# A change to a kernel

A Trainium2 kernel in raw Bass. Each change is traced through the code before it is run; then its result is given, and at the end why.

## The inputs

From the reference program:

~~~python
kernel_name = 'mk_xattn_seq_d2_seqx_r4_954af4'
~~~

The reference program's inputs, by name, type and shape:

~~~text
x: float32 [16, 256, 512]
ctx_2048: float32 [16, 256, 512]
mask_1x1xSxS2_fc1: float32 [1, 1, 256, 256]
mask_Bx1xSxS2_ff1: float32 [16, 1, 256, 256]
L0_xattn_ln1_s: float32 [512]
L0_xattn_ln1_b: float32 [512]
L0_xattn_w_qkv: float32 [512, 1536]
L0_xattn_b_qkv: float32 [1536]
L0_xattn_w_ao: float32 [512, 512]
L0_xattn_b_ao: float32 [512]
L0_xattn_ln2_s: float32 [512]
L0_xattn_ln2_b: float32 [512]
L0_xattn_w_q: float32 [512, 512]
L0_xattn_b_q: float32 [512]
L0_xattn_w_kv: float32 [512, 1024]
L0_xattn_b_kv: float32 [1024]
L0_xattn_w_co: float32 [512, 512]
L0_xattn_b_co: float32 [512]
L0_xattn_ln3_s: float32 [512]
L0_xattn_ln3_b: float32 [512]
L0_xattn_w1: float32 [512, 2048]
L0_xattn_b1: float32 [2048]
L0_xattn_w2: float32 [2048, 512]
L0_xattn_b2: float32 [512]
L1_xattn_ln1_w: float32 [512]
L1_xattn_ln1_b: float32 [512]
L1_xattn_ln2_w: float32 [512]
L1_xattn_ln2_b: float32 [512]
L1_xattn_maa_x: float32 [512]
L1_xattn_maa_w: float32 [512]
L1_xattn_maa_k: float32 [512]
L1_xattn_maa_v: float32 [512]
L1_xattn_maa_r: float32 [512]
L1_xattn_maa_g: float32 [512]
L1_xattn_maa_w1: float32 [512, 160]
L1_xattn_maa_w2: float32 [5, 32, 512]
L1_xattn_time_decay: float32 [512]
L1_xattn_decay_w1: float32 [512, 64]
L1_xattn_decay_w2: float32 [64, 512]
L1_xattn_faaaa: float32 [32, 16, 1]
L1_xattn_Wr: float32 [512, 512]
L1_xattn_Wk: float32 [512, 512]
L1_xattn_Wv: float32 [512, 512]
L1_xattn_Wg: float32 [512, 512]
L1_xattn_Wo: float32 [512, 512]
L1_xattn_gn_w: float32 [512]
L1_xattn_gn_b: float32 [512]
L1_xattn_fmaa_k: float32 [512]
L1_xattn_fmaa_r: float32 [512]
L1_xattn_fWk: float32 [512, 512]
L1_xattn_fWr: float32 [512, 512]
L1_xattn_fWv: float32 [512, 512]
~~~

## The kernel

This version passes the check below. Parts that the changes do not touch are left out, as marked.

~~~python
from contextlib import ExitStack
import concourse.bass as bass
import numpy as np
from concourse import mybir
F32 = mybir.dt.float32
F32R = mybir.dt.float32r
ALU = mybir.AluOpType
ACT = mybir.ActivationFunctionType
AX = mybir.AxisListType.X
P = 128
B, T, C = 16, 256, 512
KC = C // P
TC = T // P
# ... lines 14 to 17 left out
RH, RS = 32, 16
# ... lines 19 to 33 left out
class Units:
# ... lines 35 to 39 left out
        for name, _, reader in uses:
# ... lines 41 to 44 left out
    def emptied(self, it, name):
        per = self.per[self.reader(name)]
        return it * per + (per + self.order[name])
    def emptied_last(self, it, name):
        return it * self.per[self.reader(name)] + self.order[name]
    def reader(self, name):
# ... lines 51 to 53 left out
    def before(self, it, name):
        here = self.at[name]
        same = [u for u in self.uses if u[1] == self.unit(name)]
        k = same.index(self.uses[here])
        last = same[k - 1]
        per = self.per[last[2]]
        return last[2], it * per + (self.order[last[0]] + (per if k else 0))
def col(cols, name, c):
    return cols[:, COL_AT[name] + c:COL_AT[name] + c + 1]
def layernorm_stats(nc, x, stats, mv, ve):
    for tc in range(TC):
        nc.vector.bn_stats(stats[:, tc, :], x[:, tc, :])
    nc.vector.drain()
    for tc in range(TC):
        nc.vector.bn_aggr(mv[:, tc, :], stats[:, tc, :])
    nc.vector.drain()
    return nc.vector.tensor_scalar(ve[:, :], mv[:, :, 1], EPS, None, ALU.add)
def layernorm_apply(nc, x, mv, rstd, xhat):
    for tc in range(TC):
        last = nc.vector.tensor_scalar(xhat[:, tc, :], x[:, tc, :], mv[:, tc, 0:1], rstd[:, tc:tc + 1],
                                       ALU.subtract, ALU.mult)
    return last
def attention_phase(nc, d, w, dsem, cross):
# ... lines 77 to 79 left out
    LT = 3
    FILLS = {0: ["k2", "ctx2"], 1: ["q3"], 2: ["k3"], 4: ["ctx3"], 5: ["v0"],
             6: ["v1"] + (["encT0", "encT1"] if cross else []), 7: ["lnT0", "lnT1", "out0"], 8: ["out1", "ctx0"], 9: ["q0"],
             10: ["k0"], 11: ["q1"], 12: ["k1", "ctx1"], 15: ["q2"]}
    PART = {"attn": ("k2", "q3", "k3", "v0", "v1", "ctx0", "ctx1"), "lag": ("ctx2", "ctx3", "out0", "out1"),
            "front": ("encT0", "encT1", "lnT0", "lnT1", "q0", "k0", "q1", "k1", "q2")}
    PART_OF = {name: part for part, names in PART.items() for name in names}
    SHIFT = {"attn": 0, "lag": -1, "front": 1}
    units = Units([(name, i % 4, "act" if name in ("lnT0", "lnT1") else "dve")
                   for i, name in enumerate(name for n in range(NH) for name in FILLS.get(n, []))])
    with ExitStack() as ctx:
        def sb(name, *shape, dtype=F32):
            return ctx.enter_context(nc.sbuf_tensor(tag + name, list(shape), dtype))
        def split(name, *shape):
            return sb(name + "_high", *shape, dtype=F32R), sb(name + "_low", *shape, dtype=F32R)
        def sem(name):
            return ctx.enter_context(nc.semaphore(tag + name))
        x_in = sb("x_in", P, TC, C)
# ... lines 98 to 109 left out
        weights = {n: split("w_" + n, P, KC, C) for n in ("q", "k", "v", "o")}
# ... lines 111 to 121 left out
        mv = sb("mv", P, TC, 2)
# ... lines 123 to 128 left out
        row_loaded, x_loaded, xb_loaded = sem("row_loaded"), sem("x_loaded"), sem("xb_loaded")
        enc_loaded, mask_loaded, out_stored = sem("enc_loaded"), sem("mask_loaded"), sem("out_stored")
        mask_released = sem("mask_released")
        filled = sem("filled")
        emptied = {"act": sem("emptied_act"), "dve": sem("emptied_dve")}
        stats_ready, rstd_ready, xhat_ready = sem("stats_ready"), sem("rstd_ready"), sem("xhat_ready")
# ... lines 135 to 162 left out
        def iterations(engine, body):
            body(-1, ("front",))
            body(0, ("attn", "front"))
            with engine.Fori(1, B - 1) as k:
                body(k, ("attn", "lag", "front"))
            body(B - 1, ("attn", "lag"))
            body(B, ("lag",))
        with nc.Block() as block:
# ... lines 171 to 238 left out
            def _(pool):
# ... lines 240 to 242 left out
                def body(k, parts):
                    for n in range(NH):
                        if n == 1 and "lag" in parts:
                            pool.wait_ge(xb_loaded, 16 * k)
                            nc.gpsimd.tensor_tensor(xb[:, :, :], xb[:, :, :],
                                                    row_out[:, :].unsqueeze(1).to_broadcast([P, TC, C]),
                                                    ALU.add).then_inc(xb_ready, 1)
                        kk, h = behind(k, n, 1)
                        if ("lag" if n < 1 else "attn") in parts:
                            pool.wait_ge(rsum_ready, head(kk, h))
                            nc.gpsimd.tensor_tensor(prob[:, h % 4, :, :], prob[:, h % 4, :, :],
                                                    rsums[:, h, :].unsqueeze(2).to_broadcast([P, TC, T]),
                                                    ALU.mult).then_inc(prob_ready, 1)
                        if n == 5 and "front" in parts:
                            pool.wait_ge(stats_ready, k + 2)
                            nc.gpsimd.tensor_tensor(rstd[:, :], ve[:, :], w["neghalf"][:, :],
                                                    ALU.pow).then_inc(rstd_ready, 1)
                iterations(pool, body)
            @block.scalar
            def _(act):
# ... lines 263 to 294 left out
                def body(k, parts):
                    for n in range(NH):
                        if "attn" in parts:
                            act.wait_ge(t_ready, head(k, n))
                            for tc in range(TC):
                                op = nc.scalar.activation(prob[:, n % 4, tc, :], t[:, n % 2, tc, :], ACT.Exp,
                                                          bias=tmin[:, n, tc:tc + 1], scale=-1.0,
                                                          accum_out=psums[:, n, tc:tc + 1])
                            op.then_inc(exp_done, 1)
                        kk, h = behind(k, n, LT)
                        if ("lag" if n < LT else "attn") in parts:
                            act.wait_ge(pt_filled, head(kk, h))
                            g = h // HPC
                            if not first(kk) or g >= 2:
                                act.wait_ge(pv_done, kk * (NH // HPC) + (g - 1))
                            nc.scalar.copy(probT[:, h % (2 * HPC), :, :], ps_t[:, h % 2, :, :]).then_inc(pt_copied, 1)
                        for name in FILLS.get(n, []):
                            if name not in SPLIT and units.reader(name) == "dve":
                                continue
                            if PART_OF[name] in parts:
                                move(k, name)
                            else:
                                nc.scalar.drain()
                                act.sem_inc(high_ready if name in SPLIT else emptied["act"], 1)
                iterations(act, body)
            @block.vector
            def _(dve):
# ... lines 322 to 377 left out
                def body(k, parts):
                    if cross and "attn" in parts:
                        take_mask(k)
                    for n in range(NH):
# ... lines 382 to 394 left out
                        kk, h = behind(k, n, 1)
# ... lines 396 to 410 left out
            def _(pe):
# ... lines 412 to 419 left out
                def fill(k, name):
# ... lines 421 to 423 left out
                    if what in ("encT", "lnT"):
# ... lines 425 to 428 left out
                        src = x_in if what == "lnT" else enc
# ... lines 430 to 450 left out
                    else:
                        kk = k + SHIFT[PART_OF[name]]
# ... lines 453 to 466 left out
                def body(k, parts):
                    for n in range(NH):
                        if "attn" in parts:
                            m, g = n // HPC, n % HPC
                            if m % 2 == 0:
                                pe.wait_ge(stacked[g], 16 * 3 * (k * 2 + (m // 2 + 1)))
                            if not first(k) or n >= 2:
                                pe.wait_ge(s_read, head(k, n - 2))
                            for tc in range(TC):
                                op = nc.tensor.matmul(ps_s[:, n % 2, tc, :], stack[:, 0, g, m, tc * P:(tc + 1) * P],
                                                      stack[:, 1, g, m, :], start=True, stop=True)
                            op.then_inc(s_filled, 1)
                        kk, h = behind(k, n, LT)
                        if ("lag" if n < LT else "attn") in parts:
                            pe.wait_ge(prob_ready, head(kk, h))
                            if not first(kk) or h >= 2:
                                pe.wait_ge(pt_copied, head(kk, h - 2))
                            for kc in range(TC):
                                for tc in range(TC):
                                    op = nc.tensor.transpose(ps_t[:, h % 2, kc, tc * P:(tc + 1) * P],
                                                             prob[:, h % 4, tc, kc * P:(kc + 1) * P], w["ident"][:, :])
                            op.then_inc(pt_filled, 1)
                        for name in FILLS.get(n, []):
                            reader, value = units.before(k + 1, name)
                            pe.wait_ge(emptied[reader], value)
                            if PART_OF[name] in parts:
                                fill(k, name)
                            else:
                                nc.tensor.drain()
                                pe.sem_inc(filled, 1)
                iterations(pe, body)
def phase_b(nc, d, w, dsem):
    with ExitStack() as ctx:
        def sb(name, *shape):
            return ctx.enter_context(nc.sbuf_tensor("b_" + name, list(shape), F32))
        def sem(name):
            return ctx.enter_context(nc.semaphore("b_" + name))
        units = Units([("lnT0", 0, "act"), ("lnT1", 1, "act")] +
                      [(f"up{i}", (i + 2) % 6, "act") for i in range(FC // 2)] +
                      [("down0", 6, "dve"), ("down1", 7, "dve")])
        NU = FC // 2
        x_in = sb("x_in", P, TC, C)
        xb = sb("xb", P, TC, C)
        x4 = sb("x4", P, TC, C)
        xhat = sb("xhat", P, TC, C)
# ... lines 512 to 516 left out
        mv = sb("mv", P, TC, 2)
# ... lines 518 to 521 left out
        row_loaded, x_loaded, x4_stored = sem("row_loaded"), sem("x_loaded"), sem("x4_stored")
        filled = sem("filled")
        emptied = {"act": sem("emptied_act"), "dve": sem("emptied_dve")}
        stats_ready, rstd_ready, xhat_ready = sem("stats_ready"), sem("rstd_ready"), sem("xhat_ready")
# ... lines 526 to 529 left out
        with nc.Block() as block:
# ... lines 531 to 549 left out
            def _(pool):
                pool.wait_ge(row_loaded, 16)
                def inverse_deviation(k):
                    pool.wait_ge(stats_ready, k)
                    nc.gpsimd.tensor_tensor(rstd[:, :], ve[:, :], w["neghalf"][:, :], ALU.pow).then_inc(rstd_ready, 1)
# ... lines 555 to 634 left out
            def _(pe):
                def unit(it, name):
                    reader, value = units.before(it, name)
# ... lines 638 to 665 left out
                            op = nc.tensor.matmul(u, act2[:, m, tc * P:(tc + 1) * P], w["w2"][:, m, :],
                                                  start=(m == 0), stop=(m == FC - 1))
                        op.then_inc(filled, 1)
# ... lines 669 to 678 stand in the diff
    units = Units([(name, i % 2, reader) for i, (name, reader) in enumerate(order)])
    STEP_OF = {name: n for n in FILLS for name, _ in FILLS[n]}
    with ExitStack() as ctx:
        def sb(name, *shape, dtype=F32):
            return ctx.enter_context(nc.sbuf_tensor("c_" + name, list(shape), dtype))
        def sem(name):
            return ctx.enter_context(nc.semaphore("c_" + name))
        state1 = sb("state1", P, KC)
        xaT = sb("xaT", P, KC, T + 1)
        sx = sb("sx", P, KC, T)
        xmix = sb("xmix", P, 2, KC, T)
        x_in = xmix[:, 0, :, :].rearrange("p (t a) n -> p t (a n)", t=TC)
# ... lines 691 to 694 left out
        vh, vl = sb("vh", P, 2, KC, T, dtype=F32R), sb("vl", P, 2, KC, T, dtype=F32R)
        bonusT = sb("bonusT", P, 2, KC, T)
        g2T = sb("g2T", P, 2, KC, T)
        s0 = sb("s0", P, 2, KC, RS)
        S = sb("S", P, 2, KC, T)
        zh, zl = sb("zh", P, 2, KC, T, dtype=F32R), sb("zl", P, 2, KC, T, dtype=F32R)
        ba, bb, bc = sb("ba", P, KC, T), sb("bb", P, KC, T), sb("bc", P, KC, T)
# ... lines 702 to 709 stand in the diff
        norm = {n: (sb(n + "_stats", P, TC, 6), sb(n + "_mv", P, TC, 2), sb(n + "_ve", P, TC), sb(n + "_rstd", P, TC))
                for n in ("ln1", "ln2")}
        NG = TC * RH
        gmean, gvar, grstd, gtmp = sb("gmean", P, NG), sb("gvar", P, NG), sb("grstd", P, NG), sb("gtmp", P, NG)
        spread, gather = sb("spread", P, RS, P, dtype=F32R), sb("gather", P, P + RS - 1, dtype=F32R)
        w = {**w, **{n: sb(n, P, KC, C) for n in LATE_C}}
        acc = ctx.enter_context(nc.psum_tensor("c_acc", [P, KC, T], F32))
# ... lines 717 to 720 left out
        x_loaded, x5_loaded, s0_loaded, out_stored = sem("x_loaded"), sem("x5_loaded"), sem("s0_loaded"), sem("out_stored")
        filled = sem("filled")
        emptied = {"act": sem("emptied_act"), "dve": sem("emptied_dve")}
        stats_ready = {n: sem(n + "_stats_ready") for n in norm}
        rstd_ready = {n: sem(n + "_rstd_ready") for n in norm}
        xhat_ready = {n: sem(n + "_xhat_ready") for n in norm}
        shift_ready, xj_ready, ruk_ready, vh_ready = sem("shift_ready"), sem("xj_ready"), sem("ruk_ready"), sem("vh_ready")
# ... lines 728 to 730 left out
        summed, acc_read = sem("summed"), sem("acc_read")
        yc_ready, sq_ready, gvar_ready, gdev_ready, zn_ready = (
            sem("yc_ready"), sem("sq_ready"), sem("gvar_ready"), sem("gdev_ready"), sem("zn_ready"))
# ... lines 734 to 736 left out
        def channels(name):
            return ps[:, units.unit(name), :].rearrange("p (c n) -> p c n", c=KC)
# ... lines 739 to 743 left out
            return [x[:, 2 * i:2 * i + 2, :].rearrange("p c n -> p (c n)") for i in range(2)]
        def step(k, n):
            return k * RS + (n + 1)
# ... lines 747 to 757 stand in the diff
            @block.sync
            def _(sp):
                sp.sem_inc(out_stored, 16)
                def load_front(s):
                    sp.dma_start(x_in[:, :, :], x_d[s]).then_inc(x_loaded, 16)
                    sp.dma_start(state1[:, :], d["state_cols"][s][:, 1, :]).then_inc(x_loaded, 16)
                def load_s0(s, par):
                    sp.dma_start(s0[:, par, :, :], d["s0"][s]).then_inc(s0_loaded, 16)
                load_front(0)
                load_s0(0, 0)
                sp.dma_start(xcT[:, 0, 0:P + RS - 1], d["gather"]).then_inc(spread_loaded, 16)
# ... lines 769 to 772 left out
                def body(k, parts, par):
                    if "back" in parts:
                        sp.wait_ge(out_stored, 16 * k)
                        sp.dma_start(x5[:, :, :], x_d[k - 1]).then_inc(x5_loaded, 16)
                        sp.dma_start(state0[:, :], d["state_cols"][k - 1][:, 0, :]).then_inc(x5_loaded, 16)
# ... lines 778 to 798 stand in the diff
                nc.gpsimd.memset(tT[:, :, :], 0.0)
                nc.gpsimd.memset(wT[:, :, :, 0:1], 0.0).then_inc(zeros_ready, 1)
                def inverse_deviation(name, count):
                    _, _, ve, rstd = norm[name]
# ... lines 803 to 812 stand in the diff
                                                    ALU.mult).then_inc(z_ready, 1)
                        if "front" in parts:
                            for i, name in enumerate(MIX):
                                if STEP_OF["m" + name] == n:
                                    pool.wait_ge(emptied["dve"], units.emptied(k + 1, "m" + name))
                                    xj = xmix[:, (i + 1) % 2, :, :]
                                    nc.gpsimd.tensor_tensor(xj, xj, xaT[:, :, 1:T + 1], ALU.add).then_inc(xj_ready, 1)
                        if n == STEP_OF["o"] and "back" in parts:
                            inverse_deviation("ln2", k)
                iterations(pool, body)
            @block.scalar
            def _(act):
                act.wait_ge(zeros_ready, 1)
                act.sem_inc(emptied["act"], units.per["act"])
# ... lines 827 to 829 left out
                nc.scalar.copy(gather[:, :], xcT[:, 0, 0:P + RS - 1]).then_inc(spread_ready, 1)
# ... lines 831 to 836 left out
                def move(k, name, par):
                    other = 1 - par
# ... lines 839 to 855 left out
                    elif name == "dec1":
                        act.wait_ge(filled, units.filled(k + 1, name))
                        nc.scalar.activation(decT[:, :], channels(name)[0:DD, 0, :], ACT.Tanh).then_inc(emptied["act"], 1)
                    elif name == "dec2":
                        if not (isinstance(k, int) and k < 1):
                            act.wait_ge(scanned, k * RS)
# ... lines 862 to 865 left out
                        nc.scalar.drain()
                        nc.scalar.activation(wT[:, other, :, 1:T], wT[:, other, :, 1:T], ACT.Exp,
                                             scale=-1.0).then_inc(emptied["act"], 1)
                    elif name == "k":
                        act.wait_ge(filled, units.filled(k + 1, name))
                        nc.scalar.copy(kT[:, other, :, :], channels(name)).then_inc(emptied["act"], 1)
                    elif name == "r":
                        if not (isinstance(k, int) and k < 1):
                            act.wait_ge(z_ready, k * RS)
                        act.wait_ge(filled, units.filled(k + 1, name))
                        nc.scalar.copy(rT[:, other, :, :], channels(name)).then_inc(emptied["act"], 1)
                    elif name == "bonus":
                        act.wait_ge(filled, units.filled(k + 1, name))
                        nc.scalar.copy(bonusT[:, other, :, :], channels(name)).then_inc(emptied["act"], 1)
                    elif name == "v":
                        act.wait_ge(filled, units.filled(k + 1, name))
                        nc.scalar.copy(vh[:, other, :, :], channels(name)).then_inc(vh_ready, 1)
                    elif name == "y":
                        act.wait_ge(yc_ready, k)
                        nc.scalar.activation(sq[:, :, :], yc[:, :, :], ACT.Square).then_inc(sq_ready, 1)
                    elif name == "zT":
                        act.wait_ge(filled, units.filled(k + 1, name))
                        for c in range(KC):
                            op = nc.scalar.activation(zT[:, c, :], channels(name)[:, c, :], ACT.Identity,
                                                      bias=col(w["cols"], "gn_b", c), scale=col(w["cols"], "gn_w", c))
                        op.then_inc(emptied["act"], 1)
                    elif name == "xcT":
                        act.wait_ge(x5_loaded, 32 * k)
                        act.wait_ge(filled, units.filled(k + 1, name))
                        shifted(name, xcT, state0, "rln2_w", "rln2_b").then_inc(emptied["act"], 1)
                    elif name == "kk":
                        act.wait_ge(filled, units.filled(k + 1, name))
                        nc.scalar.activation(kkT[:, :, :], channels(name), ACT.Relu).then_inc(emptied["act"], 1)
                        nc.scalar.drain()
                        nc.scalar.activation(kkT[:, :, :], kkT[:, :, :], ACT.Square).then_inc(kk_ready, 1)
# ... lines 901 to 903 left out
                def body(k, parts, par):
                    for n in range(STEPS):
                        if n < RS and "wkv" in parts:
                            if n == 0:
                                act.wait_ge(s0_loaded, 16 * k + 16)
                            if not first(k) or n >= 2:
                                act.wait_ge(zl_ready, step(k, n - 2))
                            nc.scalar.copy(S[:, n % 2, :, 0], s0[:, par, :, n]).then_inc(a0_ready, 1)
                        if 1 <= n <= RS and "wkv" in parts:
                            act.wait_ge(z_ready, step(k, n - 1))
                            if not first(k) or n >= 3:
                                act.wait_ge(summed, step(k, n - 3))
                            nc.scalar.copy(zh[:, (n - 1) % 2, :, :], S[:, (n - 1) % 2, :, :]).then_inc(zh_ready, 1)
                        if n == 2 and "back" in parts:
                            act.wait_ge(gvar_ready, k)
                            nc.scalar.activation(grstd[:, :], gvar[:, :], ACT.Sqrt).then_inc(gdev_ready, 1)
                        for name, reader in FILLS.get(n, []):
                            if PART_OF.get(name, "front") in parts:
                                move(k, name, par)
                            elif reader == "act":
                                nc.scalar.drain()
                                act.sem_inc(emptied["act"], 1)
                iterations(act, body)
            @block.vector
            def _(dve):
                dve.sem_inc(emptied["dve"], units.per["dve"])
                dve.sem_inc(g_used, 1)
# ... lines 931 to 934 left out
                def shift(src, dst, mixes):
                    nc.vector.tensor_tensor(dst[:, :, :], src[:, :, 0:T], src[:, :, 1:T + 1], ALU.subtract)
                    nc.vector.drain()
                    for x, mix, ready in mixes:
                        for c in range(KC):
                            op = nc.vector.scalar_tensor_tensor(x[:, c, :], dst[:, c, :], col(w["cols"], mix, c),
                                                                src[:, c, 1:T + 1], ALU.mult, ALU.add)
                        op.then_inc(ready, 1)
                def mix(k, name):
                    dve.wait_ge(filled, units.filled(k + 1, "m" + name))
                    for c in range(KC):
                        op = nc.vector.scalar_tensor_tensor(xmix[:, (MIX.index(name) + 1) % 2, c, :],
                                                            channels("m" + name)[:, c, :],
# ... lines 948 to 954 stand in the diff
                        shift(xaT, sx, [(xmix[:, 0, :, :], "maa_x", shift_ready)])
                    for name in MIX:
                        if n == STEP_OF["m" + name]:
                            mix(k, name)
                    if n == STEP_OF["r"]:
                        dve.wait_ge(emptied["act"], units.emptied(k + 1, "r"))
                        for c in range(KC):
                            op = nc.vector.scalar_tensor_tensor(bonusT[:, other, c, :], rT[:, other, c, :],
                                                                col(w["cols"], "faaaa", c), kT[:, other, c, :],
                                                                ALU.mult, ALU.mult)
                        op.then_inc(ruk_ready, 1)
                    if n == STEP_OF["v"]:
                        dve.wait_ge(vh_ready, k + 2)
                        dve.wait_ge(emptied["act"], units.emptied(k + 1, "bonus"))
                        nc.vector.tensor_tensor(vl[:, other, :, :], channels("v"), vh[:, other, :, :], ALU.subtract)
                        nc.vector.tensor_tensor(bonusT[:, other, :, :], channels("v"), bonusT[:, other, :, :],
                                                ALU.mult)
                        nc.vector.drain()
                        dve.sem_inc(emptied["dve"], 1)
                def back(k, n, other):
                    ln2 = norm["ln2"]
                    if n == 0:
                        dve.wait_ge(filled, units.filled(k + 1, "y"))
                        nc.vector.reduce_sum(gmean[:, :], groups(tokens("y")), axis=AX)
                        nc.vector.drain()
                        nc.vector.tensor_scalar(gmean[:, :], gmean[:, :], 1.0 / RS, None, ALU.mult)
                        nc.vector.drain()
                        nc.vector.tensor_tensor(groups(by_token(yc)), groups(tokens("y")), over_group(gmean),
                                                ALU.subtract)
                        nc.vector.drain()
                        dve.sem_inc(emptied["dve"], 1)
                        dve.sem_inc(yc_ready, 1)
                    if n == 1:
                        dve.wait_ge(sq_ready, k)
                        nc.vector.reduce_sum(gvar[:, :], groups(by_token(sq)), axis=AX)
                        nc.vector.drain()
                        nc.vector.tensor_scalar(gvar[:, :], gvar[:, :], 1.0 / RS, EPS, ALU.mult,
                                                ALU.add).then_inc(gvar_ready, 1)
                    if n == 3:
                        dve.wait_ge(gdev_ready, k)
                        nc.vector.reciprocal(grstd[:, :], grstd[:, :])
                        nc.vector.drain()
# ... lines 997 to 1006 left out
                    if n == STEP_OF["zT"]:
                        dve.wait_ge(emptied["act"], units.emptied(k + 1, "zT"))
                        nc.vector.tensor_tensor(zT[:, :, :], zT[:, :, :], g2T[:, other, :, :], ALU.mult).then_inc(g_used, 1)
                    if n == STEP_OF["o"]:
                        dve.wait_ge(x5_loaded, 32 * k)
                        dve.wait_ge(filled, units.filled(k + 1, "o"))
                        nc.vector.scalar_tensor_tensor(x5[:, :, :], tokens("o"), 0.5, x5[:, :, :], ALU.mult,
                                                       ALU.add).then_inc(emptied["dve"], 1)
                        nc.vector.drain()
                        layernorm_stats(nc, x5, *ln2[:3]).then_inc(stats_ready["ln2"], 1)
                    if n == STEP_OF["o"] + 1:
                        dve.wait_ge(rstd_ready["ln2"], k)
                        layernorm_apply(nc, x5, ln2[1], ln2[3], by_token(xhat)).then_inc(xhat_ready["ln2"], 1)
                    if n == STEP_OF["xcT"]:
                        dve.wait_ge(emptied["act"], units.emptied(k + 1, "xcT"))
                        shift(xcT, sxc, [(xk2, "fmaa_k", shift2_ready), (xr2, "fmaa_r", shift2_ready)])
                    if n == STEP_OF["kv"]:
                        dve.wait_ge(emptied["act"], units.emptied(k + 1, "rr"))
                        dve.wait_ge(filled, units.filled(k + 1, "kv"))
                        nc.vector.scalar_tensor_tensor(by_token(gated), by_token(rrt), 1.0, tokens("kv"), ALU.add,
                                                       ALU.mult).then_inc(emptied["dve"], 1)
# ... lines 1028 to 1049 stand in the diff
                                dve.wait_ge(zl_ready, step(k, n - 2))
                            nc.vector.tensor_tensor(S[:, n % 2, :, 1:T], kT[:, par, :, 0:T - 1], vb[:, :, 0:T - 1],
                                                    ALU.mult).then_inc(a_ready, 1)
                            nc.vector.drain()
                            dve.wait_ge(a0_ready, step(k, n))
                            nc.vector.tensor_tensor_scan(flat(S[:, n % 2, :, :]), flat(wT[:, par, :, :]),
                                                         flat(S[:, n % 2, :, :]), 0.0, ALU.mult,
                                                         ALU.add).then_inc(scanned, 1)
                        if 1 <= n <= RS and "wkv" in parts:
                            dve.wait_ge(zh_ready, step(k, n - 1))
# ... lines 1060 to 1066 stand in the diff
                        if "front" in parts:
                            front(k, n, other)
                        if "back" in parts:
                            back(k, n, other)
                        for name, reader in FILLS.get(n, []):
                            if reader == "dve" and PART_OF.get(name, "front") not in parts:
                                nc.vector.drain()
                                dve.sem_inc(emptied["dve"], 1)
                iterations(dve, body)
            @block.tensor
            def _(pe):
                pe.wait_ge(dsem["c"], 16 * len(WEIGHTS_C))
                pe.wait_ge(zeros_ready, 1)
                def to_channel_layout(name, src):
                    for c in range(KC):
                        for tc in range(TC):
# ... lines 1083 to 1108 stand in the diff
                    elif name == "t":
                        pe.wait_ge(shift_ready, k + 2)
                        for n0, n in ((0, P), (P, DM)):
                            for c in range(KC):
                                op = nc.tensor.matmul(u[0:n, n0 // P, :], w["maa_w1"][:, c, n0:n0 + n],
                                                      xmix[:, 0, c, :], start=(c == 0), stop=(c == KC - 1))
# ... lines 1115 to 1121 left out
                    elif name == "dec1":
                        pe.wait_ge(xj_ready, NMIX * k + (NMIX + 1))
                        for c in range(KC):
                            op = nc.tensor.matmul(u[0:DD, 0, :], w["decay_w1"][:, c, :], xmix[:, 1, c, :],
                                                  start=(c == 0), stop=(c == KC - 1))
                    elif name == "dec2":
                        pe.wait_ge(emptied["act"], units.emptied(k + 1, "dec1"))
                        for c in range(KC):
# ... lines 1130 to 1140 stand in the diff
                            op = nc.tensor.matmul(to, w["same_head"][:, :], src, start=True, stop=True)
                    elif name == "y":
                        pe.wait_ge(acc_read, k)
                        for tc in range(TC):
                            for c in range(KC):
                                op = nc.tensor.transpose(tokens(name)[:, tc, c * P:(c + 1) * P],
                                                         yT[:, c, tc * P:(tc + 1) * P], w["ident"][:, :])
                    elif name == "zT":
                        pe.wait_ge(zn_ready, k)
                        op = to_channel_layout(name, by_token(yc))
# ... lines 1151 to 1170 stand in the diff
                            if n == 0:
                                pe.wait_ge(spread_ready, 2)
                                pe.wait_ge(emptied["dve"], units.emptied_last(k + 1, "v"))
                            if not first(k) or n >= 1:
                                pe.wait_ge(a_ready, step(k, n - 1))
                            for to, high, low in zip(halves(vb), halves(vh[:, par, :, :]), halves(vl[:, par, :, :])):
                                nc.tensor.matmul(to, spread[:, n, :], high, start=True, stop=False)
                                op = nc.tensor.matmul(to, spread[:, n, :], low, start=False, stop=True)
                            op.then_inc(vb_filled, 1)
                        j = n - 2
                        if j >= 0 and "wkv" in parts:
                            pe.wait_ge(zl_ready, step(k, j))
                            if j == 0 and not first(k):
                                pe.wait_ge(acc_read, k)
                            pick = gather[:, RS - 1 - j:RS - 1 - j + P]
                            for to, high, low in zip(halves(acc), halves(zh[:, j % 2, :, :]), halves(zl[:, j % 2, :, :])):
                                nc.tensor.matmul(to, pick, high, start=(j == 0), stop=False)
# ... lines 1188 to 1200 stand in the diff
             "Wo": (KC, C), "fWk": (KC, C)}
LATE_C = ("fWr", "fWv")
def build_program(nc, d, out):
    with ExitStack() as ctx:
        def sb(name, *shape):
            return ctx.enter_context(nc.sbuf_tensor("w_" + name, list(shape), F32))
# ... lines 1207 to 1269 left out
~~~

## The check

Each version is built for the chip and then run in the instruction-level simulator with its race detector on. The run must end, and the outputs must be finite and agree with the reference within bounds. A version can fail by a data race, a semaphore race, a deadlock, NaN or inf, wrong values, a read of memory that it has not written, or a refusal by the build. The simulator fills memory that was never written with NaN and refuses most reads of bytes that still belong to an earlier tile.

## Change 1, to the kernel above

~~~diff
--- before.py
+++ after.py
@@ -669,10 +669,11 @@
 def phase_c(nc, d, out, w, dsem):
     STEPS = RS + 2
     MIX = ("w", "k", "r", "v", "g")
-    FILLS = {0: [("g", "dve"), ("y", "dve")], 1: [("xaT", "act")], 2: [("t", "act")], 3: [("mw", "dve"), ("mk", "dve")],
-             4: [("dec1", "act")], 5: [("dec2", "act"), ("zT", "act")], 6: [("k", "act")], 7: [("mr", "dve"), ("o", "dve")],
-             9: [("r", "act"), ("xcT", "act")], 10: [("mv", "dve"), ("kk", "act")], 11: [("bonus", "act")],
-             12: [("v", "dve")], 13: [("mg", "dve"), ("rr", "act")], 15: [("kv", "dve")]}
+    FILLS = {0: [("y", "dve"), ("xaT", "act")], 1: [("g", "dve")], 2: [("t", "act")], 3: [("mw", "dve"), ("mk", "dve")],
+             4: [("dec1", "act"), ("zT", "act")], 5: [("dec2", "act")], 6: [("o", "dve")], 8: [("k", "act"), ("mr", "dve")],
+             9: [("xcT", "act")], 10: [("r", "act"), ("mv", "dve")], 11: [("bonus", "act")], 12: [("kk", "act")],
+             14: [("v", "dve"), ("mg", "dve")], 16: [("rr", "act")], 17: [("kv", "dve")]}
+    BEGUN = {0: "g", 5: "o", 7: "k", 9: "r", 11: "kk", 13: "v", 15: "rr"}
     PART_OF = {"g": "wkv", "y": "back", "zT": "back", "o": "back", "xcT": "back", "kk": "back", "rr": "back",
                "kv": "back"}
     order = [f for n in range(STEPS) for f in FILLS.get(n, [])]
@@ -702,8 +703,8 @@
         x5 = sb("x5", P, TC, C)
         state0 = sb("state0", P, KC)
         xcT = sb("xcT", P, KC, T + 1)
-        yT, sxc, gated = ba, ba, ba
-        yc, xhat, xk2, kkT = bb, bb, bb, bb
+        yT, sxc = ba, ba
+        yc, xhat, xk2, kkT, gated = bb, bb, bb, bb, bb
         sq, zT, xr2, rrt = bc, bc, bc, bc
         def by_token(x):
             return x[:, :, :].rearrange("p (t a) n -> p t (a n)", t=TC)
@@ -747,11 +748,13 @@
         def first(k):
             return isinstance(k, int) and k == 0
         def iterations(engine, body):
-            body(-1, ("front",), 1)
-            body(0, ("wkv", "front"), 0)
-            with engine.Fori(1, B - 1, 2) as k:
-                body(k, ("wkv", "back", "front"), 1)
-                body(k + 1, ("wkv", "back", "front"), 0)
+            body(-1, ("front", "norm"), 1)
+            body(0, ("wkv", "front", "norm"), 0)
+            with engine.Fori(1, B - 3, 2) as k:
+                body(k, ("wkv", "back", "front", "norm"), 1)
+                body(k + 1, ("wkv", "back", "front", "norm"), 0)
+            body(B - 3, ("wkv", "back", "front", "norm"), 1)
+            body(B - 2, ("wkv", "back", "front"), 0)
             body(B - 1, ("wkv", "back"), 1)
             body(B, ("back",), 0)
         with nc.Block() as block:
@@ -778,21 +781,13 @@
                     if "front" in parts and not (isinstance(k, int) and k < 0):
                         sp.wait_ge(a0_ready, step(k, 0))
                         load_s0(k + 1, 1 - par)
-                    if not (isinstance(k, int) and k >= B - 2):
+                    if "norm" in parts:
                         sp.wait_ge(filled, units.filled(k + 1, "v"))
                         load_front(k + 2)
                     if "back" in parts:
                         sp.wait_ge(out_ready, k)
                         sp.dma_start(out_d[k - 1], x5[:, :, :]).then_inc(out_stored, 16)
-                body(-1, ("front",), 1)
-                body(0, ("wkv", "front"), 0)
-                with sp.Fori(1, B - 3, 2) as k:
-                    body(k, ("wkv", "back", "front"), 1)
-                    body(k + 1, ("wkv", "back", "front"), 0)
-                body(B - 3, ("wkv", "back", "front"), 1)
-                body(B - 2, ("wkv", "back", "front"), 0)
-                body(B - 1, ("wkv", "back"), 1)
-                body(B, ("back",), 0)
+                iterations(sp, body)
                 sp.wait_ge(out_stored, (B + 1) * 16)
             @block.gpsimd
             def _(pool):
@@ -803,10 +798,11 @@
                     pool.wait_ge(stats_ready[name], count)
                     nc.gpsimd.tensor_tensor(rstd[:, :], ve[:, :], w["neghalf"][:, 0:TC],
                                             ALU.pow).then_inc(rstd_ready[name], 1)
+                inverse_deviation("ln1", 1)
                 def body(k, parts, par):
                     for n in range(STEPS):
-                        if n == 0 and "front" in parts:
-                            inverse_deviation("ln1", k + 2)
+                        if n == RS and "norm" in parts:
+                            inverse_deviation("ln1", k + 3)
                         if n < RS and "wkv" in parts:
                             pool.wait_ge(scanned, step(k, n))
                             nc.gpsimd.tensor_tensor(S[:, n % 2, :, :], S[:, n % 2, :, :], rT[:, par, :, :],
@@ -948,7 +944,7 @@
                                                             col(w["cols"], "maa_" + name, c), sx[:, c, :], ALU.add, ALU.mult)
                     op.then_inc(emptied["dve"], 1)
                 def front(k, n, other):
-                    if n == 1:
+                    if n == 0:
                         dve.wait_ge(emptied["act"], units.emptied(k + 1, "xaT"))
                         if not (isinstance(k, int) and k < 0):
                             dve.wait_ge(filled, units.filled(k, "v"))
@@ -1028,22 +1024,18 @@
                         nc.vector.drain()
                         nc.vector.scalar_tensor_tensor(x5[:, :, :], by_token(gated), 0.5, x5[:, :, :], ALU.mult,
                                                        ALU.add).then_inc(out_ready, 1)
+                def layernorm_begin(s):
+                    nc.vector.drain()
+                    dve.wait_ge(x_loaded, 32 * s + 32)
+                    layernorm_stats(nc, x_in, *norm["ln1"][:3]).then_inc(stats_ready["ln1"], 1)
+                def layernorm_end(s):
+                    dve.wait_ge(rstd_ready["ln1"], s + 1)
+                    layernorm_apply(nc, x_in, norm["ln1"][1], norm["ln1"][3], x_in).then_inc(xhat_ready["ln1"], 1)
+                layernorm_begin(0)
+                layernorm_end(0)
                 def body(k, parts, par):
                     other = 1 - par
-                    ln1 = norm["ln1"]
                     for n in range(STEPS):
-                        if n == 0 and "back" in parts:
-                            nc.vector.drain()
-                            dve.wait_ge(summed, k * RS)
-                            nc.vector.tensor_tensor(yT[:, :, :], acc[:, :, :], bonusT[:, other, :, :],
-                                                    ALU.add).then_inc(acc_read, 1)
-                        if n == 0 and "front" in parts:
-                            nc.vector.drain()
-                            dve.wait_ge(x_loaded, 32 * k + 64)
-                            layernorm_stats(nc, x_in, *ln1[:3]).then_inc(stats_ready["ln1"], 1)
-                        if n == 1 and "front" in parts:
-                            dve.wait_ge(rstd_ready["ln1"], k + 2)
-                            layernorm_apply(nc, x_in, ln1[1], ln1[3], x_in).then_inc(xhat_ready["ln1"], 1)
                         if n < RS and "wkv" in parts:
                             dve.wait_ge(vb_filled, step(k, n))
                             if not first(k) or n >= 2:
@@ -1060,7 +1052,16 @@
                             half = (n - 1) % 2
                             nc.vector.tensor_tensor(zl[:, half, :, :], S[:, half, :, :], zh[:, half, :, :],
                                                     ALU.subtract).then_inc(zl_ready, 1)
-                        if n == 0 and "wkv" in parts:
+                        if n == RS and "norm" in parts:
+                            layernorm_begin(k + 2)
+                        if n == RS + 1 and "norm" in parts:
+                            layernorm_end(k + 2)
+                        if n == RS + 1 and "wkv" in parts:
+                            nc.vector.drain()
+                            dve.wait_ge(summed, k * RS + RS)
+                            nc.vector.tensor_tensor(yT[:, :, :], acc[:, :, :], bonusT[:, par, :, :],
+                                                    ALU.add).then_inc(acc_read, 1)
+                        if n == STEP_OF["g"] and "wkv" in parts:
                             dve.wait_ge(th_ready, k + 1)
                             nc.vector.scalar_tensor_tensor(g2T[:, par, :, :], g2T[:, par, :, :], 1.0, channels("g"),
                                                            ALU.add, ALU.mult).then_inc(emptied["dve"], 1)
@@ -1083,26 +1084,28 @@
                             op = nc.tensor.transpose(channels(name)[:, c, tc * P:(tc + 1) * P],
                                                      src[:, tc, c * P:(c + 1) * P], w["ident"][:, :])
                     return op
-                def project(name, weights, src):
-                    for m in range(KC):
+                def part_of(count, half):
+                    return range(half * (count // 2), (half + 1) * (count // 2))
+                def project(name, weights, src, half):
+                    for m in part_of(KC, half):
                         for c in range(KC):
                             op = nc.tensor.matmul(channels(name)[:, m, :], weights[:, c, m * P:(m + 1) * P],
                                                   src[:, c, :], start=(c == 0), stop=(c == KC - 1))
                     return op
-                def project_to_tokens(name, src, weights):
-                    for tc in range(TC):
+                def project_to_tokens(name, src, weights, half):
+                    for tc in part_of(TC, half):
                         for c in range(KC):
                             op = nc.tensor.matmul(tokens(name)[:, tc, :], src[:, c, tc * P:(tc + 1) * P],
                                                   weights[:, c, :], start=(c == 0), stop=(c == KC - 1))
                     return op
-                def mixed(k, i, name):
+                def mixed(k, i, name, half):
                     pe.wait_ge(xj_ready, NMIX * k + (NMIX + i + 1))
-                    return project(name, w["W" + name], xmix[:, (i + 1) % 2, :, :])
-                def fill(k, name, other):
+                    return project(name, w["W" + name], xmix[:, (i + 1) % 2, :, :], half)
+                def fill(k, name, other, half):
                     u = channels(name)
                     if name == "g":
                         pe.wait_ge(xj_ready, NMIX * k + NMIX)
-                        op = project(name, w["Wg"], xmix[:, 1, :, :])
+                        op = project(name, w["Wg"], xmix[:, 1, :, :], half)
                     elif name == "xaT":
                         pe.wait_ge(xhat_ready["ln1"], k + 2)
                         op = to_channel_layout(name, x_in)
@@ -1130,11 +1133,11 @@
                             op = nc.tensor.matmul(u[:, c, :], w["decay_w2"][0:DD, c * P:(c + 1) * P], decT[:, :],
                                                   start=True, stop=True)
                     elif name == "k":
-                        op = mixed(k, 1, name)
+                        op = mixed(k, 1, name, half)
                     elif name == "r":
-                        op = mixed(k, 2, name)
+                        op = mixed(k, 2, name, half)
                     elif name == "v":
-                        op = mixed(k, 3, name)
+                        op = mixed(k, 3, name, half)
                     elif name == "bonus":
                         pe.wait_ge(ruk_ready, k + 2)
                         for to, src in zip(halves(u), halves(bonusT[:, other, :, :])):
@@ -1151,20 +1154,22 @@
                     elif name == "o":
                         pe.wait_ge(late_loaded, 16 * len(LATE_C))
                         pe.wait_ge(g_used, k + 1)
-                        op = project_to_tokens(name, zT, w["Wo"])
+                        op = project_to_tokens(name, zT, w["Wo"], half)
                     elif name == "xcT":
                         pe.wait_ge(xhat_ready["ln2"], k)
                         op = to_channel_layout(name, by_token(xhat))
                     elif name == "kk":
                         pe.wait_ge(shift2_ready, 2 * k - 1)
-                        op = project(name, w["fWk"], xk2)
+                        op = project(name, w["fWk"], xk2, half)
                     elif name == "rr":
                         pe.wait_ge(shift2_ready, 2 * k)
-                        op = project_to_tokens(name, xr2, w["fWr"])
+                        op = project_to_tokens(name, xr2, w["fWr"], half)
                     else:
                         pe.wait_ge(kk_ready, k)
-                        op = project_to_tokens(name, kkT, w["fWv"])
-                    op.then_inc(filled, 1)
+                        project_to_tokens(name, kkT, w["fWv"], 0)
+                        op = project_to_tokens(name, kkT, w["fWv"], 1)
+                    if half:
+                        op.then_inc(filled, 1)
                 def body(k, parts, par):
                     for n in range(STEPS):
                         if n < RS and "wkv" in parts:
@@ -1188,13 +1193,20 @@
                                 op = nc.tensor.matmul(to, pick, low, start=False, stop=(j == RS - 1))
                             op.then_inc(summed, 1)
                         for name, _ in FILLS.get(n, []):
+                            if name not in BEGUN.values():
+                                reader, value = units.before(k + 1, name)
+                                pe.wait_ge(emptied[reader], value)
+                            if PART_OF.get(name, "front") in parts:
+                                fill(k, name, 1 - par, 1)
+                            else:
+                                nc.tensor.drain()
+                                pe.sem_inc(filled, 1)
+                        if n in BEGUN:
+                            name = BEGUN[n]
                             reader, value = units.before(k + 1, name)
                             pe.wait_ge(emptied[reader], value)
                             if PART_OF.get(name, "front") in parts:
-                                fill(k, name, 1 - par)
-                            else:
-                                nc.tensor.drain()
-                                pe.sem_inc(filled, 1)
+                                fill(k, name, 1 - par, 0)
                 iterations(pe, body)
 WEIGHTS_C = {"Wk": (KC, C), "Wv": (KC, C), "Wr": (KC, C), "Wg": (KC, C), "maa_w1": (KC, NMIX * DM),
              "maa_w2": (2, C), "decay_w1": (KC, DD), "decay_w2": (C,), "same_head": (P,),
~~~

### Trace

1. The hunks in order.
- `FILLS` is reordered and `BEGUN` added. This changes the two PSUM units (`i % 2`), the order within `emptied`/`filled`, and the steps of `xaT`, `g` and others.
- `gated` moves from `ba` to `bb`.
- `iterations` gains the part "norm" and peels bodies B-3 and B-2.
- SP uses `iterations`; `load_front` is gated by "norm".
- Pool runs the `ln1` deviation once up front, then at n == RS with count k + 3.
- DVE `front` does its `shift` at n == 0 instead of 1.
- The `ln1` layernorm moves to steps 16 and 17. `yT` moves from step 0 of the next body to step 17, using `bonusT[:, par]`. `g2T` moves to `STEP_OF["g"]`.
- PE splits projections into halves. Only half 1 increments `filled`.

2. Units. The order is y0 xaT1 g0 t1 mw0 mk1 dec1-0 zT1 dec2-0 o1 k0 mr1 xcT0 r1 mv0 bonus1 kk0 v1 mg0 rr1 kv0, 21 uses. Can a begun half overwrite a unit still in use? `g` begins at the end of step 0 after `before` = y, with no unit-0 use until step 1. `o` begins at 5 after zT, `k` at 7 after dec2, `r` at 9 after mr, `kk` at 11 after mv, `v` at 13 after bonus, `rr` at 15 after v. None of these intervals contains another use of the same unit. Each begun name takes its `pe.wait_ge(emptied[reader], value)` at the begin.

3. Halves. `part_of(4, 0)` is m = 0, 1, and each m is 256 fp32 = 1024 bytes, so half 0 is the first 2 KiB bank and half 1 the second. For `tokens`, tc 0 and tc 1 are one bank each. The Trainium skill's PSUM page says a first matmul clears the bits of its whole bank and quadrants. Within one bank each m finishes its four accumulations before the next m starts, so no partial sum is lost.

4. `gated` in `bb`. Can DVE overwrite `kkT` under the kv matmuls? DVE has `dve.wait_ge(filled, units.filled(k + 1, "kv"))`, and that increment sits on the last matmul of half 1. Closed. `yT` into `ba` at step 17 follows `sxc`, used by DVE at step 9, and the old yT read, covered by DVE's wait on `filled` of y. Closed.

5. Layernorm counts. `load_front(0)` gives `x_loaded` 32 and `layernorm_begin(0)` asks 32. Body -1 loads s = 1 and asks 32*1+32 = 64. Body 13 = B-3 loads s = 15 and asks 512, after 16 loads. Pool's counts are 1, then k + 3 = 2 at k = -1; DVE asks s + 1 = 2. PE's xaT asks `xhat_ready` k + 2, which is 1 in body -1 and 2 in body 0. All agree. The load overwrites `xmix[:, 0]` only after `filled` of v, its last reader.

6. `xaT` fill now precedes the g wait on `xj_ready`. Could ACT overwrite `xaT` under Pool's mg addition of the previous body? Pool issues that addition at step 14, then the deviation at step 16. `rstd_ready` leads to `layernorm_end`, `xhat_ready`, PE's xaT and `filled`. That chain covers it, given that the later small Pool instruction follows the earlier one. The skill warns that consecutive Pool instructions do not synchronise the cores, but completion of the later one needs all eight, each of which runs its instructions in sequence.

7. `acc_read`. Body 0 step 17 gives 1, and the y fill of body 1 asks 1. `summed` is asked at k*RS + RS, and PE's last j = 15 is at n = 17, so the count is 16 for body 0. Does PE reach that increment before needing anything from DVE after its own wait? At n = 17 PE needs `zl_ready` of step 15, which DVE emits at n = 16. Closed.

8. Step 0 of a body with all parts, on ACT. Body 1 has parts wkv, back, front, norm. The loop is `for name, reader in FILLS.get(n, [])` with [y, xaT]. `move` is called whatever the reader is. So ACT first takes the branch `elif name == "y": act.wait_ge(yc_ready, k)`, that is `yc_ready` >= 1, and only afterwards `move(k, "xaT")`, which makes the xaT increment of `emptied["act"]`.

9. The same step on DVE. The order in `body` is the S block, then `if "front" in parts: front(k, n, other)`, then `if "back" in parts: back(k, n, other)`. `front` at n == 0 now begins with `dve.wait_ge(emptied["act"], units.emptied(k + 1, "xaT"))`. `yc_ready` is incremented by `dve.sem_inc(yc_ready, 1)` inside `back` at n == 0, after `front` returns. Is there a cycle?

10. Numbers at k = 1. `emptied(2, "xaT")` is 2*per + per + order. The start increment is per, and bodies -1 and 0 add per each, so 3*per stands. `order` of xaT is its position among the act readers, where it is first. The missing increment is therefore ACT's own xaT move of body 1. ACT sits before it on `yc_ready` >= 1. Bodies -1 and 0 lack "back", so no printed line has incremented `yc_ready`. A hidden start increment (lines 931 to 934) would leave the wait short of guarding yc in the passing code; the counts `gvar_ready, k` and `sq_ready, k` are likewise written for none.

11. Can another engine break it? PE fills y and xaT without trouble, since `acc_read` and `xhat_ready` are already met. It then waits for y emptied, which is also in DVE's `back`. Before the change the xaT wait was at n == 1, after `back(k, 0)`, and ACT's xaT stood in step 1. Nothing now stands between the two waits.

12. Weighing. Buffers, banks and counts close. The circle is certain on every schedule: DVE waits for ACT's xaT in `front(1, 0)`, and ACT waits for DVE's yc in `back(1, 0)`. Bodies -1 and 0 pass because y is not moved there. The forecast is a stop in body 1, step 0.

Verdict before the run: it deadlocks (chance of passing: 3 in 100).

### Result

The version deadlocked.

~~~text
DeadlockException: Deadlock detected!
simulate(): machine quiescent with 7 timeline(s) still parked — deadlock:
  Core 0: DVE waits for ACT, ACT waits for DVE.
  The program has branches, so an instruction said to be still to come may never run.
  Core 0: DVE is stuck at I-12739 (FusedRegOps, just before kernel.py:932): c_emptied_act (Sem198) is 33 and must be >= 34. ACT I-7470 (Activation, kernel.py:830) would add 1, but comes 8 instructions after I-7448, where ACT is stuck; 65 more instructions would add to it.
  Core 0: ACT is stuck at I-7448 (Activation, kernel.py:881): c_yc_ready (Sem221) is 0 and must be >= 1. DVE I-8618 (EventSemaphore, just before kernel.py:1043) would add 1, but comes 14 instructions after I-12739, where DVE is stuck; 5 more instructions would add to it.
  Core 0: SP is stuck at I-12717 (FusedRegOps, just before kernel.py:765): c_filled (Sem197) is 44 and must be >= 60. PE I-10484 (Matmult, kernel.py:1149) adds 1 on each pass of its loop, and PE is stuck in that loop at I-12748; 125 more instructions would add to it.
  Core 0: PE is stuck at I-12748 (FusedRegOps, just before kernel.py:1092): c_emptied_dve (Sem199) is 30 and must be >= 31. DVE I-8617 (Drain, just after kernel.py:978) would add 1, but comes 13 instructions after I-12739, where DVE is stuck; 59 more instructions would add to it.
  Core 0: PL is stuck at I-6959 (TensorTensor, kernel.py:808): c_scanned (Sem215) is 17 and must be >= 18. DVE I-8588 (TensorScalarPtr, kernel.py:1047) adds 1 on each pass of its loop, and DVE is stuck in that l
~~~

## Trying a fix

Steps 8 to 10 found it: DVE needs `c_emptied_act` 34 against 33, ACT `c_yc_ready` 1 against 0. `back` must run before `front`. The same change put mg and v in step 14, where `mix` makes v's `emptied["dve"]` increment, releasing `rr` early; v must precede it.

~~~diff
--- before.py
+++ after.py
@@ -950,7 +950,4 @@
                             dve.wait_ge(filled, units.filled(k, "v"))
                         shift(xaT, sx, [(xmix[:, 0, :, :], "maa_x", shift_ready)])
-                    for name in MIX:
-                        if n == STEP_OF["m" + name]:
-                            mix(k, name)
                     if n == STEP_OF["r"]:
                         dve.wait_ge(emptied["act"], units.emptied(k + 1, "r"))
@@ -968,4 +965,7 @@
                         nc.vector.drain()
                         dve.sem_inc(emptied["dve"], 1)
+                    for name in MIX:
+                        if n == STEP_OF["m" + name]:
+                            mix(k, name)
                 def back(k, n, other):
                     ln2 = norm["ln2"]
@@ -1066,8 +1066,8 @@
                             nc.vector.scalar_tensor_tensor(g2T[:, par, :, :], g2T[:, par, :, :], 1.0, channels("g"),
                                                            ALU.add, ALU.mult).then_inc(emptied["dve"], 1)
+                        if "back" in parts:
+                            back(k, n, other)
                         if "front" in parts:
                             front(k, n, other)
-                        if "back" in parts:
-                            back(k, n, other)
                         for name, reader in FILLS.get(n, []):
                             if reader == "dve" and PART_OF.get(name, "front") not in parts:
~~~

At step 0 `back` now needs only PE's y fill, and its `yc_ready` lets ACT reach xaT before `front` waits. Running v before mg restores the order that `units` counts, so `rr` starts after v is read. Step 3 now waits for `gdev_ready` before mw, and step 10 handles r before mv; neither closes a circle in the printed lines. Left-out lines and faults beyond body 1 remain the risk, but a pass is likelier. Chance of passing: 77 in 100.

The patched version passed the check.

The run confirms the reordered version in the simulator; it was not run on a chip. The patch cures the circle and gives up some freedom: the step 3 mixes now stand behind `gdev_ready`, and mv behind r. "`back` must run before `front`" is too strong, since moving ACT's `y` wait behind `xaT` would also break the circle. The mg and v hunk was not tested alone.

## Why change 1 failed

The rule comes from the code and the message: a wait must not stand ahead, in one stream, of what its producer waits for. Before the change, `xaT` and its DVE wait stood in step 1, after `back(k, 0, other)`, which kept the two waits apart. A chip would hang too (not run), because ScalarE and VectorE queues are strict FIFO by the Trainium skill's TensorE page.

The trace in hindsight. Steps 8 to 10 decided it. The zero in `c_yc_ready` settles step 10's doubt about a start increment in the left-out lines, and PE's stop in step 11 is confirmed.

Step 12 is false in "Buffers, banks and counts close". At step 14 of the failing version, DVE runs `mix` for mg before the `v` block, while the unit order is v, then mg. Step 2 accepted "`rr` at 15 after v" without looking at DVE's order. In the printed lines, PE's other waits at step 15 ask for `a_ready` of step 14, `zl_ready` of step 13 and `shift2_ready` of step 9, and DVE issues all three before `front` of step 14. They do not hold `rr` back until `channels("v")` is read. The deadlock came first, so no run showed this overwrite. The patched version puts v first.

To carry over. When fills are reordered, above all where two come to share a step, write out each engine's stream around them, front and back blocks included: check that no wait precedes what its producer needs, and that a shared count rises in the order the unit list assumes.
